# A change to a kernel

A Trainium2 kernel in Tile for eight cores. Each change is traced through the code before it is run; then its result is given, and at the end why.

## The inputs

From the reference program:

~~~python
kernel_name = 'mk_seq_preln_d1_jaxref_r8_90b794'
~~~

The reference program's inputs, by name, type and shape, before any split over the cores:

~~~text
L0_attn_x: bfloat16 [4, 1024, 128]
L0_attn_wq: bfloat16 [128, 128]
L0_attn_w_down: bfloat16 [128, 64]
L0_attn_wk_up: bfloat16 [64, 128]
L0_attn_wv_up: bfloat16 [64, 128]
L0_attn_wo: bfloat16 [128, 128]
L0_ffn_gate_w: bfloat16 [8, 128]
L0_ffn_gate_k: bfloat16 [8, 128, 512]
L0_ffn_up_k: bfloat16 [8, 128, 512]
L0_ffn_down_k: bfloat16 [8, 512, 128]
L0_ffn_sh_gate: bfloat16 [128, 256]
L0_ffn_sh_up: bfloat16 [128, 256]
L0_ffn_sh_down: bfloat16 [256, 128]
~~~

## The kernel

This version passes the check below.

~~~python
import numpy as np
import ml_dtypes
from contextlib import ExitStack
from concourse import mybir, bass
BF = mybir.dt.bfloat16
F32 = mybir.dt.float32
I32 = mybir.dt.int32
ACT = mybir.ActivationFunctionType
ALU = mybir.AluOpType
AX = mybir.AxisListType
B, T, E, H, D = 4, 1024, 128, 16, 8
NE, F, FS = 8, 512, 256
EPS = 1e-5
SCALE = float(1.0 / np.sqrt(D))
SAFE = 70.0
CAP = 104
def _guard_tabs():
    e = np.arange(128)
    hb = (e[:, None] // 8 == e[None, :] // 8).astype(np.float32)
    return np.concatenate([hb, np.ones((128, 1))], axis=1).astype(np.float32)
def _mask_tab():
    q, u, key = np.arange(128)[:, None, None], np.arange(4)[None, :, None], np.arange(T)[None, None, :]
    return np.where(key // 32 <= 8 * u + q // 16, 0.0, -1e30).astype(ml_dtypes.bfloat16)
def _route_tabs():
    p, c = np.arange(128)[:, None], np.arange(128)[None, :]
    t = np.concatenate([p <= c, np.ones((128, 128)), (p == c) - 1.0 / 128, np.arange(1, CAP + 1)[None, :] + 0 * p], axis=1)
    return t.astype(ml_dtypes.bfloat16)
def input_shard_spec():
    return {"L0_attn_x": (("core_a", "core_b"), None, None)}
def _rope():
    inv = 1.0 / 10000.0 ** (np.arange(0, D, 2, dtype=np.float32) / D)
    ang = np.outer(np.arange(T, dtype=np.float32), inv)
    e = np.arange(E)
    cos = np.cos(ang)[:, (e % D) // 2].T
    sin = np.sin(ang)[:, (e % D) // 2].T * np.where(e % 2 == 0, -1.0, 1.0)[:, None]
    return np.stack([cos, sin], axis=1).astype(ml_dtypes.bfloat16)
def _consts():
    c = np.zeros((128, 320), np.float32)
    c[:, 0:128] = np.eye(128)
    key, q = np.arange(128)[:, None], np.arange(64)[None, :]
    c[:, 128:192] = (key // 32) <= (q // 16)
    c[:, 192:256] = c[:, 128:192]
    for h in range(16):
        c[8 * h:8 * h + 8, 256 + h] = 1.0
    return c.astype(ml_dtypes.bfloat16)
def kernel(tc, ins, outs):
    nc = tc.nc
    x, out = ins["L0_attn_x"], outs[0]
    wq, wd = ins["L0_attn_wq"], ins["L0_attn_w_down"]
    wk, wv, wo = ins["L0_attn_wk_up"], ins["L0_attn_wv_up"], ins["L0_attn_wo"]
    gw, gk, uk, dk = ins["L0_ffn_gate_w"], ins["L0_ffn_gate_k"], ins["L0_ffn_up_k"], ins["L0_ffn_down_k"]
    sg, su, sd = ins["L0_ffn_sh_gate"], ins["L0_ffn_sh_up"], ins["L0_ffn_sh_down"]
    ropek_d = nc.inline_tensor(_rope(), name="ropek_tab")
    cst_d = nc.inline_tensor(_consts(), name="cst_tab")
    mt_d = nc.inline_tensor(_mask_tab(), name="mask_tab")
    gt_d = nc.inline_tensor(_guard_tabs(), name="guard_tab")
    rt_d = nc.inline_tensor(_route_tabs(), name="route_tab")
    with tc.sbuf_pool(name="w", bufs=1) as W, tc.sbuf_pool(name="wk", bufs=2) as K, \
            tc.psum_pool(name="ps", bufs=1) as PS, ExitStack() as stack:
        PA = stack.enter_context(tc.psum_pool(name="pa", bufs=1))
        def ps2(name, dtype=F32, shape=None):
            return PA.tile(shape or [128, 1024], dtype, tag="s", bufs=2, name=name)
        def psp(name, dtype=F32, shape=None):
            return PA.tile(shape or [128, 512], dtype, tag="p", bufs=1, name=name)
        def pst(name, dtype=F32, shape=None):
            return PS.tile(shape or [128, 512], dtype, tag="t", bufs=1, name=name)
        epst = W.tile([128, 1], F32, name="epst")
        nc.vector.memset(epst[:], EPS)
        zt = W.tile([128, 512], BF, name="zt")
        nc.vector.memset(zt[:], 0.0)
        wsq = W.tile([128, 1], F32, name="wsq")
        s2_pe = nc.tensor.snap((nc.tensor.partition_id() & 1) * 2)
        s2_dv = nc.vector.snap((nc.vector.partition_id() & 1) * 2)
        xt = W.tile([128, 2, 4, E], BF, name="xt")
        xr = x[0].rearrange("(hh p i) e -> hh p (i e)", i=4, hh=2)
        nc.sync.dma_start(out=xt[:, 0].rearrange("p i e -> p (i e)"), in_=xr[0])
        cst = W.tile([128, 320], BF, name="cst")
        nc.scalar.dma_start(out=cst[:], in_=cst_d[:])
        wd_s = W.tile([E, 64], BF, name="wd_s")
        nc.scalar.dma_start(out=wd_s[:], in_=wd[:])
        nc.sync.dma_start(out=xt[:, 1].rearrange("p i e -> p (i e)"), in_=xr[1])
        wkv_s = W.tile([64, 2, E], BF, name="wkv_s")
        nc.sync.dma_start(out=wkv_s[:, 0], in_=wk[:])
        nc.sync.dma_start(out=wkv_s[:, 1], in_=wv[:])
        nc.scalar.activation(wsq[:], epst[:], ACT.Sqrt, bias=epst[:])
        wq2 = W.tile([E, 2, E], BF, name="wq2")
        nc.sync.dma_start(out=wq2[:, 0], in_=wq[:])
        ropek = W.tile([128, 2, T], BF, name="ropek")
        nc.sync.dma_start(out=ropek[:, :, 0:512], in_=ropek_d[:, :, 0:512])
        nc.sync.dma_start(out=ropek[:, :, 512:], in_=ropek_d[:, :, 512:])
        ropeq = ropek[:].rearrange("e a (r i) -> e a r i", i=4)
        wo_s = W.tile([E, E], BF, name="wo_s")
        nc.sync.dma_start(out=wo_s[:], in_=wo[:])
        rtab = W.tile([128, 384 + CAP], BF, name="rtab")
        nc.sync.dma_start(out=rtab[:], in_=rt_d[:])
        iota = rtab[:, 384:384 + CAP]
        gtab = W.tile([128, 129], F32, name="gtab")
        nc.sync.dma_start(out=gtab[:], in_=gt_d[:])
        gw_s = W.tile([NE, E], BF, name="gw_s")
        nc.sync.dma_start(out=gw_s[:], in_=gw[:])
        sgu_s = W.tile([E, 2, FS], BF, name="sgu_s")
        nc.sync.dma_start(out=sgu_s[:, 0], in_=sg[:])
        nc.sync.dma_start(out=sgu_s[:, 1], in_=su[:])
        sd_s = W.tile([128, 2, E], BF, name="sd_s")
        nc.sync.dma_start(out=sd_s[:], in_=sd[:].rearrange("(p c) d -> p c d", c=2))
        gk_s = W.tile([E, NE, F], BF, name="gk_s")
        uk_s = W.tile([E, NE, F], BF, name="uk_s")
        dk_s = W.tile([128, NE, 4, E], BF, name="dk_s")
        for e0 in range(0, NE, 4):
            nc.sync.dma_start(out=gk_s[:, e0:e0 + 4], in_=gk[e0:e0 + 4].rearrange("n d f -> d n f"))
            nc.sync.dma_start(out=uk_s[:, e0:e0 + 4], in_=uk[e0:e0 + 4].rearrange("n d f -> d n f"))
            nc.sync.dma_start(out=dk_s[:, e0:e0 + 4], in_=dk[e0:e0 + 4].rearrange("n (p c) d -> p n c d", c=4))
        mtab = W.tile([128, 4, T], BF, name="mtab")
        nc.sync.dma_start(out=mtab[:], in_=mt_d[:])
        ident = cst[:, 0:128]
        dmask = cst[:, 128:256]
        hm = W.tile([128, H], F32, name="hm")
        nc.gpsimd.tensor_copy(out=hm[:], in_=cst[:, 256:272])
        va = W.tile([128, 8, H, 9], BF, name="va")
        nc.gpsimd.memset(va[:, :, :, 8:9], 1.0)
        warm = ps2("warm")
        nc.tensor.matmul(warm[:, 0:256], lhsT=zt[:, 0:128], rhs=zt[:, bass.ds(s2_pe, 256)], start=True, stop=True)
        for m in range(2):
            nc.tensor.matmul(warm[:, 512 * m:512 * m + 512], lhsT=zt[:, 0:128], rhs=zt[:], start=True, stop=True)
        wdv = W.tile([128, 1], BF, name="wdv")
        nc.vector.tensor_copy(out=wdv[:], in_=zt[:, bass.ds(s2_dv, 1)])
        def swap_pairs(eng, dst, src):
            d3 = dst.rearrange("k (n two) -> k n two", two=2)
            s3 = src.rearrange("k (n two) -> k n two", two=2)
            for a in range(2):
                if eng is nc.scalar:
                    eng.copy(out=d3[:, :, a], in_=s3[:, :, 1 - a])
                else:
                    eng.tensor_copy(out=d3[:, :, a], in_=s3[:, :, 1 - a])
        swap_pairs(nc.gpsimd, wq2[:, 1], wq2[:, 0])
        mv = W.tile([128, 2, 4, 2], F32, name="mv")
        rs = W.tile([128, 2, 4], F32, name="rs")
        xn = W.tile([128, 2, 4, E], BF, name="xn")
        xnT = W.tile([E, 256, 4], BF, name="xnT")
        xnf = xnT[:].rearrange("e p i -> e (p i)")
        wex = W.tile([128, 1], F32, name="wex")
        st = W.tile([128, 2, 4, 6], F32, name="st")
        def bn_stats(hh, i):
            nc.vector.bn_stats(out=st[:, hh, i], in_=xt[:, hh, i])
        def bn_aggr(hh):
            for i in range(4):
                nc.vector.bn_aggr(out=mv[:, hh, i], in_=st[:, hh, i])
        nb1 = W.tile([128, 2], F32, name="nb1")
        def ln1_norm(hh, i, eng):
            rsc = rs[:, hh, i:i + 1]
            if eng is nc.scalar:
                eng.activation(xn[:, hh, i], xt[:, hh, i], ACT.Identity, scale=rsc, bias=nb1[:, i:i + 1])
            else:
                eng.tensor_scalar(out=xn[:, hh, i], in0=xt[:, hh, i], scalar1=mv[:, hh, i, 0:1], scalar2=rsc,
                                  op0=ALU.subtract, op1=ALU.mult)
        def ln1_transpose(hh, g, ps):
            pt = ps("pt", BF, [128, 1024])
            ptv = pt[:, 0:256].rearrange("e (i p) -> e i p", i=2)
            for i in range(2):
                nc.tensor.transpose(ptv[:, i], xn[:, hh, 2 * g + i], ident)
            return ptv
        def ln1_evac(hh, g, ptv, eng):
            xh = xnf[:, 512 * hh:512 * hh + 512].rearrange("e (p i) -> e p i", i=4)[:, :, 2 * g:2 * g + 2]
            if eng is nc.scalar:
                eng.copy(out=xh, in_=ptv.rearrange("e i p -> e p i"))
            else:
                eng.tensor_copy(out=xh, in_=ptv.rearrange("e i p -> e p i"))
        qm = W.tile([128, 2, H, 256], BF, name="qm")
        qT = W.tile([128, 512], BF, name="qT")
        kT = W.tile([128, T], BF, name="kT")
        def proj_q_mm(hf, ps):
            q_ps = ps("q_ps")
            for a in range(2):
                nc.tensor.matmul(q_ps[:, 256 * a:256 * a + 256], lhsT=wq2[:, a],
                                 rhs=xnT[:, 128 * hf:128 * hf + 128, bass.ds(s2_pe, 2)], start=True, stop=True)
            return q_ps
        def proj_q_mult(hf, q_ps):
            tmp = K.tile([128, 2, 256], BF, name="rtmp")
            nc.vector.tensor_tensor(out=tmp[:].rearrange("e a (r j) -> e a r j", j=2),
                                    in0=q_ps[:, 0:512].rearrange("e (a r j) -> e a r j", a=2, j=2),
                                    in1=ropeq[:, :, 128 * hf:128 * hf + 128, bass.ds(s2_dv, 2)], op=ALU.mult)
            return tmp
        def proj_q_add(hf, tmp):
            nc.vector.tensor_tensor(out=qT[:, 256 * hf:256 * hf + 256], in0=tmp[:, 0], in1=tmp[:, 1], op=ALU.add)
        def proj_q(hf, ps):
            proj_q_add(hf, proj_q_mult(hf, proj_q_mm(hf, ps)))
        def mask_q(hf, h, eng):
            dst, src, sc = qm[:, hf, h], qT[:, 256 * hf:256 * hf + 256], hm[:, h:h + 1]
            if eng is nc.scalar:
                nc.scalar.activation(dst, src, ACT.Copy, scale=sc)
            else:
                eng.tensor_scalar_mul(dst, src, sc)
        def proj_k_mm(lo, n, ps):
            k_ps = ps("k_ps")
            for a in range(2):
                nc.tensor.matmul(k_ps[:, n * a:n * a + n], lhsT=wk2[:, a], rhs=xnf[:, lo:lo + n], start=True, stop=True)
            return k_ps
        def proj_k_mult(lo, n, k_ps):
            tmp = K.tile([128, 2, n], BF, name=f"rtmp{n}")
            nc.vector.tensor_tensor(out=tmp[:], in0=k_ps[:, 0:2 * n].rearrange("e (a n) -> e a n", a=2),
                                    in1=ropek[:, :, lo:lo + n], op=ALU.mult)
            return tmp
        def proj_k_add(lo, n, tmp):
            nc.vector.tensor_tensor(out=kT[:, lo:lo + n], in0=tmp[:, 0], in1=tmp[:, 1], op=ALU.add)
        def proj_k(lo, n, ps):
            proj_k_add(lo, n, proj_k_mult(lo, n, proj_k_mm(lo, n, ps)))
        def proj_v(c, ps):
            v_ps = ps("v_ps")
            for t in (2 * c, 2 * c + 1):
                nc.tensor.matmul(v_ps[:, 128 * (t % 2):128 * (t % 2) + 128], lhsT=xnf[:, 128 * t:128 * t + 128], rhs=wvc[:],
                                 start=True, stop=True)
            nc.vector.tensor_copy(out=va[:, 2 * c:2 * c + 2, :, 0:8],
                                  in_=v_ps[:, 0:256].rearrange("k (t h d) -> k t h d", t=2, d=8))
        def emit_scores(hf, o_ps, pieces):
            s_ps = ps2("s_ps")
            off = 0
            locs = []
            for (pair, t) in pieces:
                q0 = max(0, 64 * t - 256 * hf)
                n = 256 - q0
                for b in range(2):
                    nc.tensor.matmul(s_ps[:, 512 * b + off:512 * b + off + n], lhsT=kT[:, 128 * t:128 * t + 128],
                                     rhs=qm[:, hf, 2 * pair + b, q0:256], start=True, stop=True)
                locs.append((pair, t, off, q0, n))
                off += n
            p_sb = K.tile([128, 2, 512], BF, name="p_sb", bufs=8)
            nc.scalar.activation(p_sb[:, :, 0:off], s_ps[:].rearrange("k (b n) -> k b n", b=2)[:, :, 0:off], ACT.Exp, scale=SCALE)
            def mask():
                dst = [(o, n) for (pair, t, o, q0, n) in locs if t >= 4 * hf]
                if dst:
                    if len(dst) == 4 and dst[1][0] != 128:
                        pd = p_sb[:].rearrange("k b (c n) -> k b c n", n=256)[:, :, :, 0:128]
                        md = dmask
                    else:
                        step = dst[1][0] - dst[0][0]
                        assert all(o == step * k for k, (o, n) in enumerate(dst))
                        pd = p_sb[:].rearrange("k b (c n) -> k b c n", n=step)[:, :, 0:len(dst), 0:64]
                        md = dmask[:, 0:64]
                    sh = [128, 2, pd.shape[2], pd.shape[3]]
                    nc.vector.tensor_tensor(out=pd, in0=pd, in1=md.unsqueeze(1).unsqueeze(1).to_broadcast(sh), op=ALU.mult)
            def av():
                todo = []
                for (pair, t, o, q0, n) in locs:
                    for b in range(2):
                        for m in range(2):
                            c0 = 128 * m - q0
                            if c0 <= -128:
                                continue
                            lo = max(c0, 0)
                            todo.append((lo - c0, m, 2 * pair + b, b, o + lo, t))
                todo.sort(key=lambda z: -z[0])
                return [lambda a=a: one(*a) for a in todo]
            def one(p0, m, h, b, lo, t):
                nc.tensor.matmul(o_ps[p0:128, 144 * m + 9 * h:144 * m + 9 * h + 9], lhsT=p_sb[:, b, lo:lo + 128 - p0],
                                 rhs=va[:, t, h], start=False, stop=False, skip_group_check=True)
            return mask, av
        gwT = W.tile([128, 136], BF, name="gwT")
        rw = W.tile([128, 2, 2, NE], BF, name="rw")
        rwf = W.tile([128, 2, NE], F32, name="rwf")
        xT = W.tile([E, 2, 2, 128], BF, name="xT")
        def router_prep():
            t_ps = psp("gwT_ps", BF, [128, 1024])
            nc.tensor.transpose(t_ps[:, 0:NE], gw_s[:], ident[0:NE, 0:NE])
            nc.tensor.transpose(t_ps[:, 8:136], wo_s[:], ident)
            yield
            nc.vector.tensor_copy(out=gwT[:], in_=t_ps[:, 0:136])
            yield
            for k in range(2):
                r_ps = psp("rw_ps")
                if k == 0:
                    nc.tensor.matmul(r_ps[:, 0:NE], lhsT=rtab[:, 256:384], rhs=gwT[:, 0:NE], start=True, stop=True)
                else:
                    for a in range(2):
                        nc.tensor.matmul(r_ps[:, 0:NE], lhsT=gwT[:, 8:136], rhs=rw[:, 0, a], start=(a == 0), stop=(a == 1))
                yield
                nc.vector.tensor_copy(out=rwf[:, k], in_=r_ps[:, 0:NE])
                nc.vector.tensor_copy(out=rw[:, k, 0], in_=rwf[:, k])
                nc.vector.tensor_tensor(out=rw[:, k, 1], in0=rwf[:, k], in1=rw[:, k, 0], op=ALU.subtract)
                yield
            for hf in range(2):
                x_ps = psp("xT_ps", BF, [128, 1024])
                for j in range(2):
                    nc.tensor.transpose(x_ps[:, 128 * j:128 * j + 128], xt[:, hf, bass.ds(s2_pe + j, 1)], ident)
                yield
                nc.vector.tensor_copy(out=xT[:, hf].rearrange("e j r -> e (j r)"), in_=x_ps[:, 0:256])
                yield
        iota4 = W.tile([128, CAP, 4], BF, name="iota4")
        nc.gpsimd.tensor_copy(out=iota4[:], in_=iota.unsqueeze(2).to_broadcast([128, CAP, 4]))
        x2bs = {}
        cnt2 = W.tile([1, 2, NE], F32, name="cnt2")
        xgs, pTs = {}, {}
        an_all = W.tile([128, 2, 2, H, D], BF, name="an_all")
        xnb_all = W.tile([128, 2, 2, E], BF, name="xnb_all")
        val_all = W.tile([128, 2, 2, NE], F32, name="val_all")
        cw_all = W.tile([128, 2, 2, NE], BF, name="cw_all")
        cmf = W.tile([1, 1], F32, name="cmf")
        cmax = W.tile([1, 1], I32, name="cmax")
        top2 = W.tile([128, 2, 8], F32, name="top2")
        nc.gpsimd.memset(top2[:], 3e38)
        mhalf = W.tile([128, 2], F32, name="mhalf")
        nc.gpsimd.memset(mhalf[:], -0.5)
        memo = {}
        def wt(shape, dtype, name):
            if name not in memo:
                memo[name] = W.tile(shape, dtype, name=name)
            return memo[name]
        def transition(hf, o_ps, mk_y, redo=False):
            cpy = (lambda o, i: nc.scalar.copy(out=o, in_=i)) if hf else (lambda o, i: nc.vector.tensor_copy(out=o, in_=i))
            cpy_act = nc.scalar.copy if hf else nc.vector.tensor_copy
            an, xnb, val, cw = an_all[:, hf], xnb_all[:, hf], val_all[:, hf], cw_all[:, hf]
            if not redo:
                ov = o_ps[:, 0:288].rearrange("p (m h n) -> p m h n", m=2, n=9)
                rden = wt([128, 2, H], F32, name=f"rden{hf}")
                for m in range(2):
                    nc.vector.reciprocal(rden[:, m], ov[:, m, :, 8])
                for m in range(2):
                    nc.vector.tensor_tensor(out=an[:, m], in0=ov[:, m, :, 0:8], in1=rden[:, m].unsqueeze(2).to_broadcast([128, H, D]), op=ALU.mult)
            yield
            aT_ps = pst("aT_ps", BF, [128, 1024])
            for m in range(2):
                nc.tensor.transpose(aT_ps[:, 128 * m:128 * m + 128], an[:, m].rearrange("p h d -> p (h d)"), ident)
            y_ps = mk_y()
            nc.tensor.matmul(y_ps[:, 0:256], lhsT=ident, rhs=xt[:, hf, bass.ds(s2_pe, 2)], start=False, stop=False, skip_group_check=True)
            aT = wt([E, 2, 128], BF, name=f"aT{hf}")
            yield
            nc.vector.tensor_copy(out=aT[:], in_=aT_ps[:, 0:256].rearrange("e (r j) -> e j r", j=2))
            yield
            for j in range(2):
                nc.tensor.matmul(y_ps[:, 128 * j:128 * j + 128], lhsT=aT[:, j], rhs=wo_s[:],
                                 start=False, stop=False, skip_group_check=True)
            lg_ps = pst("lg_ps")
            for j in range(2):
                for k, l in ((1, xT[:, hf, j]), (0, aT[:, j])):
                    for a in range(2):
                        nc.tensor.matmul(lg_ps[:, NE * j:NE * j + NE], lhsT=l, rhs=rw[:, 1 - k, a], start=(k == 1 and a == 0),
                                         stop=(k == 0 and a == 1))
            lg = lg_ps[:, 0:16].rearrange("p (j n) -> p j n", j=2)
            yield
            st2 = wt([128, 2, 6], F32, name=f"st2{hf}")
            mv2 = wt([128, 2, 2], F32, name=f"mv2{hf}")
            top = wt([128, 2, 8], F32, name=f"top{hf}")
            pick = wt([128, 2, NE], F32, name=f"pick{hf}")
            sel = wt([128, 2, NE], BF, name=f"sel{hf}")
            z = wt([128, 2, NE], F32, name=f"z{hf}")
            th = wt([128, 2, NE], F32, name=f"th{hf}")
            ex = wt([128, 2, NE], F32, name=f"ex{hf}")
            r = wt([128, 2], F32, name=f"r{hf}")
            v = wt([128, 2], F32, name=f"v{hf}")
            nb2 = wt([128, 2], F32, name=f"nb2{hf}")
            for j in range(2):
                nc.vector.bn_stats(out=st2[:, j], in_=y_ps[:, 128 * j:128 * j + 128])
            for j in range(2):
                nc.vector.max(out=top[:, j], in_=lg[:, j])
            for j in range(2):
                nc.vector.bn_aggr(out=mv2[:, j], in_=st2[:, j])
            nc.gpsimd.tensor_scalar_add(v[:], mv2[:, :, 1], EPS)
            if hf:
                nc.gpsimd.tensor_scalar_mul(nb2[:], mv2[:, :, 0], -1.0)
            nc.gpsimd.tensor_tensor(out=r[:], in0=v[:], in1=mhalf[:], op=ALU.pow)
            if hf:
                nc.gpsimd.tensor_tensor(out=nb2[:], in0=nb2[:], in1=r[:], op=ALU.mult)
            nc.vector.tensor_copy(out=top2[:, :, 0:2], in_=top[:, :, 0:2])
            nc.vector.tensor_tensor(out=z[:], in0=top[:, :, 0:1].to_broadcast([128, 2, NE]), in1=lg, op=ALU.subtract)
            for j in range(2):
                nc.vector.match_replace(out=pick[:, j], in_to_replace=top2[:, j], in_values=lg[:, j], imm_value=3e38)
            nc.gpsimd.tensor_tensor(out=z[:], in0=z[:], in1=r[:].unsqueeze(2).to_broadcast([128, 2, NE]), op=ALU.mult)
            nc.vector.tensor_scalar(out=sel[:], in0=pick[:], scalar1=1e38, scalar2=None, op0=ALU.is_ge)
            yield
            pos_ps = pst("pos_ps")
            nc.tensor.matmul(pos_ps[:, 0:NE], lhsT=rtab[:, 0:128], rhs=sel[:, 0], start=True, stop=True)
            for j in range(2):
                nc.tensor.matmul(pos_ps[:, NE:2 * NE], lhsT=rtab[:, 128 - 128 * j:256 - 128 * j], rhs=sel[:, j],
                                 start=(j == 0), stop=(j == 1))
            for j in range(2):
                nc.tensor.matmul(pos_ps[0:1, 16:16 + NE], lhsT=rtab[:, 128:129], rhs=sel[:, j], start=(j == 0), stop=(j == 1))
            for j in range(2):
                if hf:
                    nc.scalar.activation(xnb[:, j], y_ps[:, 128 * j:128 * j + 128], ACT.Identity, scale=r[:, j:j + 1], bias=nb2[:, j:j + 1])
                else:
                    nc.vector.tensor_scalar(out=xnb[:, j], in0=y_ps[:, 128 * j:128 * j + 128], scalar1=mv2[:, j, 0:1], scalar2=r[:, j:j + 1],
                                            op0=ALU.subtract, op1=ALU.mult)
            yield
            vg = wt([128, 2, NE], BF, name=f"vg{hf}")
            nc.vector.tensor_tensor(out=vg[:], in0=pos_ps[:, 0:16].rearrange("p (j n) -> p j n", j=2), in1=sel[:], op=ALU.mult)
            nc.vector.tensor_copy(out=cnt2[:, hf], in_=pos_ps[0:1, 16:16 + NE])
            pm = wt([128, 2, 2, CAP, 4], BF, name=f"pm{hf}")
            def onehot(g):
                for j in range(2):
                    nc.vector.tensor_tensor(out=pm[:, g, j], in0=iota4[:], in1=vg[:, j, 4 * g:4 * g + 4].unsqueeze(1).to_broadcast([128, CAP, 4]),
                                            op=ALU.is_equal)
            def pick_of(j, n):
                return pm[:, n // 4, j, :, n % 4]
            onehot(0)
            nc.gpsimd.tensor_copy(out=val, in_=vg[:])
            if hf and not redo:
                nc.vector.reduce_max(out=cmf[:], in_=cnt2[:].rearrange("o h n -> o (h n)"), axis=AX.X)
                nc.vector.tensor_tensor(out=cmax[:], in0=cmf[:], in1=cntf[:], op=ALU.add)
            yield
            nc.scalar.activation(th[:], z[:], ACT.Tanh, scale=0.5)
            num = wt([128, 2, NE], F32, name=f"num{hf}")
            nc.gpsimd.tensor_scalar_add(z[:], th[:], 1.0)
            nc.gpsimd.tensor_scalar(out=num[:], in0=th[:], scalar1=-1.0, scalar2=1.0, op0=ALU.mult, op1=ALU.add)
            xg = wt([E, NE, CAP], BF, name=f"xg{hf}")
            pT = wt([CAP, NE, 256], BF, name=f"pT{hf}")
            def gather(g):
                xg_ps = pst("xg_ps")
                for j in range(2):
                    nc.tensor.matmul(xg_ps[:, 0:4 * CAP], lhsT=xnb[:, j], rhs=pm[:, g, j].rearrange("p s n -> p n s"),
                                     start=(j == 0), stop=(j == 1))
                return xg_ps
            x2b = wt([E, 256], BF, name=f"x2b{hf}")
            den = wt([128, 2], F32, name=f"den{hf}")
            dg = wt([128, 2, NE, 128], BF, name=f"dg{hf}")
            x2bs[hf], xgs[hf], pTs[hf] = x2b, xg, pT
            if hf or not redo:
                xg_ps = gather(0)
                yield
                cpy(xg[:, 0:4].rearrange("e n s -> e (n s)"), xg_ps[:, 0:4 * CAP])
            onehot(1)
            nc.vector.reciprocal(z[:], z[:])
            nc.gpsimd.tensor_tensor(out=ex[:], in0=num[:], in1=z[:], op=ALU.mult)
            nc.gpsimd.tensor_tensor(out=pick[:], in0=sel[:], in1=ex[:], op=ALU.mult)
            yield
            if hf or not redo:
                xg_ps = gather(1)
                yield
                cpy(xg[:, 4:8].rearrange("e n s -> e (n s)"), xg_ps[:, 0:4 * CAP])
            nc.vector.reduce_sum(out=den[:], in_=ex[:], axis=AX.X)
            nc.vector.reciprocal(den[:], den[:])
            nc.gpsimd.tensor_tensor(out=cw, in0=pick[:], in1=den[:].unsqueeze(2).to_broadcast([128, 2, NE]), op=ALU.mult)
            for g in range(2):
                for j in range(2):
                    nc.gpsimd.tensor_tensor(out=dg[:, j, 4 * g:4 * g + 4], in0=ident.unsqueeze(1).to_broadcast([128, 4, 128]),
                                            in1=cw[:, j, 4 * g:4 * g + 4].unsqueeze(2).to_broadcast([128, 4, 128]), op=ALU.mult)
            yield
            x2_ps = pst("x2_ps", BF, [128, 1024])
            for j in range(2):
                nc.tensor.transpose(x2_ps[:, 128 * j:128 * j + 128], xnb[:, j], ident)
            yield
            cpy(x2b[:], x2_ps[:, 0:256])
            yield
            if redo:
                return
            for g in range(4):
                pT_ps = pst("pT_ps")
                for n in range(2):
                    for j in range(2):
                        nc.tensor.matmul(pT_ps[0:CAP, 256 * n + 128 * j:256 * n + 128 * j + 128], lhsT=pick_of(j, 2 * g + n),
                                         rhs=dg[:, j, 2 * g + n], start=True, stop=True)
                yield
                (nc.vector.tensor_copy if g % 2 else cpy_act)(out=pT[:, 2 * g:2 * g + 2].rearrange("s n t -> s (n t)"), in_=pT_ps[0:CAP, 0:512])
                yield
        sgv = sgu_s[:].rearrange("d g (p c) -> d g c p", c=2)
        gkv = gk_s[:].rearrange("d n (p c) -> d n c p", c=4)
        ukv = uk_s[:].rearrange("d n (p c) -> d n c p", c=4)
        class Unit:
            def __init__(self, hf, n):
                self.hf, self.n, self.y = hf, n, ys[hf]
                self.w = 512 if n < 0 else 4 * CAP
                self.done = 0
                self.before_if = hf == 0 and n < 0
                self.sl = K.tile([128, 512], BF, name="sl", bufs=3)
                self.a = K.tile([128, 512], BF, name="a", bufs=3)
            def live(self):
                if self.done == 0:
                    return [self.a[:]]
                return [self.yw[:]] if self.done == 1 and self.n >= 0 else []
            def up(self, k, ps=None):
                if ps is None:
                    ps = PF.tile([128, 512], F32, tag="f", bufs=4, name=f"f{k}")
                if k == 0:
                    self.p0 = ps
                else:
                    self.p1 = ps
                for c in range(2 if self.n < 0 else 4):
                    if self.n < 0:
                        o, w, rhs = ps[:, 256 * c:256 * c + 256], sgv[:, k, c], x2bs[self.hf][:]
                    else:
                        o, w, rhs = ps[:, CAP * c:CAP * c + CAP], (gkv, ukv)[k][:, self.n, c], xgs[self.hf][:, self.n]
                    nc.tensor.matmul(o, lhsT=w, rhs=rhs, start=True, stop=True)
            def silu(self):
                nc.scalar.activation(self.sl[:, 0:self.w], self.p0[:, 0:self.w], ACT.Silu)
            def mult(self):
                nc.vector.tensor_tensor(out=self.a[:, 0:self.w], in0=self.p1[:, 0:self.w], in1=self.sl[:, 0:self.w], op=ALU.mult)
            def down(self, k):
                if k == 0 and self.n >= 0:
                    self.yo = (PF if self.n % 2 else PS).tile([128, 512], F32, tag="yo" if self.n % 2 else "y", bufs=1, name="yo")[0:CAP, 0:128]
                if k == 1:
                    self.done = 1
                if self.n < 0:
                    for j in range(2):
                        nc.tensor.matmul(self.y[:, 128 * j:128 * j + 128], lhsT=self.a[:, 256 * k + 128 * j:256 * k + 128 * j + 128],
                                         rhs=sd_s[:, k], start=False, stop=False, skip_group_check=True)
                    return
                for c in (2 * k, 2 * k + 1):
                    nc.tensor.matmul(self.yo, lhsT=self.a[:, CAP * c:CAP * c + CAP], rhs=dk_s[:, self.n, c],
                                     start=(c == 0), stop=(c == 3), skip_group_check=True)
            def evac(self):
                if self.n >= 0:
                    self.yw = K.tile([CAP, 128], BF, name="yw", bufs=8)
                    nc.scalar.copy(out=self.yw[:], in_=self.yo)
            def combine(self):
                self.done = 2
                if self.n >= 0:
                    for j in range(2):
                        nc.tensor.matmul(self.y[:, 128 * j:128 * j + 128], lhsT=pTs[self.hf][:, self.n, 128 * j:128 * j + 128],
                                         rhs=self.yw[:], start=False, stop=False, skip_group_check=True)
        LAG = 6
        NU = 9
        units, todo = [], []
        def unit(p):
            units.append(Unit(p // NU, p % NU if p % NU < NE else -1))
            return units[p]
        def early_up(p):
            ps = ps2("fu")
            u = unit(p)
            for k in range(2):
                u.up(k, ps[:, 512 * k:512 * k + 512])
        def ffn_step(i):
            p, k = divmod(i, 2)
            def at(d):
                q = (i - d) // 2
                return units[q] if (i - d) % 2 == 0 and 0 <= q < len(units) else None
            if 2 <= p < 2 * NU:
                (units[p] if k else unit(p)).up(k)
            for d, f in ((1, "silu"), (2, "mult"), (LAG, 0), (LAG + 1, 1), (LAG + 1, "evac")):
                u = at(d)
                if u is None:
                    continue
                if isinstance(f, int):
                    u.down(f)
                elif f != "mult" or not u.before_if:
                    getattr(u, f)()
                if f == "silu" and u.before_if:
                    u.mult()
                if f == "evac":
                    todo.append((max(i + 2, HOLD), u))
            for _ in range(2):
                if todo and todo[0][0] <= i:
                    todo.pop(0)[1].combine()
        def one_pass(hf, n):
            vs = K.tile([128, 2, 1], F32, name="ovs", bufs=1)
            cs = K.tile([128, 2, 1], BF, name="ocs", bufs=1)
            p2 = K.tile([128, 2, CAP], BF, name="op2", bufs=1)
            x2 = K.tile([E, CAP], BF, name="ox2", bufs=1)
            sl = K.tile([128, 4, CAP], BF, name="osl", bufs=1)
            a = K.tile([128, 4, CAP], BF, name="oa", bufs=1)
            t2 = K.tile([CAP, 256], BF, name="ot2", bufs=1)
            w2 = K.tile([CAP, 1], F32, name="ow2", bufs=1)
            yw = K.tile([CAP, 128], BF, name="oyw", bufs=1)
            nc.vector.tensor_copy(out=vs[:], in_=val_all[:, bass.ds(hf, 1), :, bass.ds(n, 1)])
            nc.vector.tensor_copy(out=cs[:], in_=cw_all[:, bass.ds(hf, 1), :, bass.ds(n, 1)])
            for j in range(2):
                nc.vector.tensor_scalar(out=p2[:, j], in0=iota, scalar1=vs[:, j], scalar2=None, op0=ALU.is_equal)
            ps = pst("ov_x")
            for j in range(2):
                nc.tensor.matmul(ps[:, 0:CAP], lhsT=xnb_all[:, bass.ds(hf, 1), j], rhs=p2[:, j], start=(j == 0), stop=(j == 1))
            nc.vector.tensor_copy(out=x2[:], in_=ps[:, 0:CAP])
            for k, wv in enumerate((gkv, ukv)):
                ps = pst(f"ov_f{k}")
                for c in range(4):
                    nc.tensor.matmul(ps[:, CAP * c:CAP * c + CAP], lhsT=wv[:, bass.ds(n, 1), c], rhs=x2[:], start=True, stop=True)
                pv = ps[:, 0:4 * CAP].rearrange("p (c s) -> p c s", c=4)
                if k == 0:
                    nc.scalar.activation(sl[:], pv, ACT.Silu)
                else:
                    nc.vector.tensor_tensor(out=a[:], in0=pv, in1=sl[:], op=ALU.mult)
            ps = pst("ov_t")
            for j in range(2):
                nc.tensor.matmul(ps[0:CAP, 128 * j:128 * j + 128], lhsT=p2[:, j], rhs=ident, start=True, stop=True)
            for j in range(2):
                nc.tensor.matmul(ps[0:CAP, 256:257], lhsT=p2[:, j], rhs=cs[:, j], start=(j == 0), stop=(j == 1))
            nc.vector.tensor_copy(out=t2[:], in_=ps[0:CAP, 0:256])
            nc.vector.tensor_copy(out=w2[:], in_=ps[0:CAP, 256:257])
            ps = pst("ov_y")
            for c in range(4):
                nc.tensor.matmul(ps[0:CAP, 0:128], lhsT=a[:, c], rhs=dk_s[:, bass.ds(n, 1), c], start=(c == 0), stop=(c == 3))
            nc.vector.tensor_scalar_mul(yw[:], ps[0:CAP, 0:128], w2[:])
            for j in range(2):
                nc.tensor.matmul(memo["yy"][:, bass.ds(hf * 256 + 128 * j, 128)], lhsT=t2[:, 128 * j:128 * j + 128], rhs=yw[:],
                                 start=False, stop=False, skip_group_check=True)
        ovw = out[:].rearrange("b (hf p s j) e -> hf p b (s j e)", hf=2, p=128, s=2)
        def send(hf, y_ps):
            mine = W.tile([128, 256], BF, name=f"mine{hf}")
            every = W.tile([128, 8, 256], BF, name=f"every{hf}")
            nc.vector.tensor_copy(out=mine[:], in_=y_ps[:, 0:256])
            with tc.collective(replica_groups=[list(range(8))], shared_outs=[every[:]], sems=1) as cc:
                (recv,) = cc.sems
                cc.remote_dma_broadcast_einops(every[:], mine[:], remote_sem=recv, repeat="R p f -> S p R f")
                cc.wait_inc(recv, 16, acquire=[every[:]])
            ev = every[:].rearrange("p (b s) f -> p b (s f)", s=2)
            for b in range(2):
                eng = nc.scalar if (hf == 1 and b == 1) else nc.sync
                eng.dma_start(out=ovw[hf][:, 2 * b:2 * b + 2], in_=ev[:, 2 * b:2 * b + 2])
        def masks(hf, lo, hi, eng=nc.vector):
            if eng is nc.gpsimd:
                sh = [128, hi - lo, 256]
                eng.tensor_tensor(out=qm[:, hf, lo:hi], in0=qT[:, 256 * hf:256 * hf + 256].unsqueeze(1).to_broadcast(sh),
                                  in1=cst[:, 256 + lo:256 + hi].unsqueeze(2).to_broadcast(sh), op=ALU.mult)
                return
            for h in range(lo, hi):
                mask_q(hf, h, eng)
        MANUAL = {mybir.EngineType.PE, mybir.EngineType.DVE, mybir.EngineType.Activation}
        oB = PS.tile([128, 512], F32, tag="o", bufs=1, name="oB")
        oA = PS.tile([128, 512], F32, tag="y", bufs=1, name="oA")
        def keep_warm(n):
            for _ in range(n):
                nc.tensor.matmul(oA[:, 0:128], lhsT=zt[:, 0:128], rhs=zt[:, 0:128], start=True, stop=True, skip_group_check=True)
        with tc.manual_schedule(engines=MANUAL):
            for i in range(4):
                bn_stats(0, i)
            bn_aggr(0)
            for i in range(3):
                bn_stats(1, i)
            wdT_ps = ps2("wdT_ps", BF, [128, 2048])
            nc.tensor.transpose(wdT_ps[0:64, 0:128], wd_s[:], ident)
            wdT = W.tile([64, E], BF, name="wdT")
            sd = W.tile([128, 2, 4], F32, name="sd")
            nc.scalar.activation(sd[:, 0], mv[:, 0, :, 1], ACT.Sqrt, bias=epst[:])
            nc.scalar.copy(out=wdT[:], in_=wdT_ps[0:64, 0:128])
            wc_ps = ps2("wc_ps")
            nc.tensor.matmul(wc_ps[:, 0:256], lhsT=wdT[:], rhs=wkv_s[:].rearrange("l a e -> l (a e)"), start=True, stop=True)
            nc.tensor.matmul(oB[:, 0:288], lhsT=zt[:, 0:128], rhs=zt[:, 0:288], start=True, stop=False, skip_group_check=True)
            nc.vector.reciprocal(rs[:, 0], sd[:, 0])
            wk2 = W.tile([E, 2, E], BF, name="wk2")
            wvc = W.tile([E, E], BF, name="wvc")
            nc.scalar.copy(out=wk2[:, 0], in_=wc_ps[:, 0:128])
            swap_pairs(nc.scalar, wk2[:, 1], wc_ps[:, 0:128])
            for i in range(3):
                ln1_norm(0, i, nc.vector)
            ln1_norm(0, 3, nc.gpsimd)
            pt0 = ln1_transpose(0, 0, psp)
            pt1 = ln1_transpose(0, 1, pst)
            keep_warm(5)
            ln1_evac(0, 0, pt0, nc.scalar)
            bn_stats(1, 3)
            ln1_evac(0, 1, pt1, nc.vector)
            bn_aggr(1)
            nc.scalar.copy(out=wvc[:], in_=wc_ps[:, 128:256])
            nc.scalar.activation(sd[:, 1], mv[:, 1, :, 1], ACT.Sqrt, bias=epst[:])
            nc.scalar.activation(wex[:], sd[:, 1, 0:1], ACT.Exp, scale=-1.0)
            q_ps = proj_q_mm(0, ps2)
            k_ps = proj_k_mm(0, 128, ps2)
            keep_warm(13)
            qt = proj_q_mult(0, q_ps)
            kt = proj_k_mult(0, 128, k_ps)
            proj_q_add(0, qt)
            proj_k_add(0, 128, kt)
            masks(0, 0, 2)
            nc.vector.reciprocal(rs[:, 1], sd[:, 1])
            masks(0, 2, 3)
            nc.vector.scalar_tensor_tensor(out=nb1[:], in0=mv[:, 1, 0:2, 0], scalar=-1.0, in1=rs[:, 1, 0:2], op0=ALU.mult, op1=ALU.mult)
            masks(0, 3, 4, nc.scalar)
            ln1_norm(1, 0, nc.scalar)
            ln1_norm(1, 1, nc.scalar)
            masks(0, 12, 14, nc.gpsimd)
            masks(0, 14, 16, nc.gpsimd)
            ln1_norm(1, 2, nc.gpsimd)
            ln1_norm(1, 3, nc.gpsimd)
        ys = {}
        def mk_y(hf):
            def f():
                if hf == 0:
                    if "yy" not in memo:
                        memo["yy"] = PS.tile([128, 512], F32, tag="o", bufs=1, name="yy")
                    nc.tensor.matmul(memo["yy"][:], lhsT=zt[:, 0:128], rhs=zt[:], start=True, stop=False, skip_group_check=True)
                ys[hf] = memo["yy"][:, 256 * hf:256 * hf + 256]
                return ys[hf]
            return f
        mxq = W.tile([128, 1], F32, name="mxq")
        mxk = W.tile([128, 2], F32, name="mxk")
        gfl = W.tile([128, 2], F32, name="gfl")
        cnt = W.tile([1, 1], I32, name="cnt")
        cntf = W.tile([1, 1], F32, name="cntf")
        def absmax(dst, src):
            nc.vector.tensor_reduce(out=dst, in_=src, axis=AX.X, op=ALU.max, apply_absolute_value=True)
        def guard_bound():
            absmax(mxk[:, 1:2], kT[:, 512:1024])
            nc.vector.tensor_tensor(out=mxk[:, 0:1], in0=mxk[:, 0:1], in1=mxk[:, 1:2], op=ALU.max)
            nc.vector.tensor_tensor(out=gfl[:, 0:1], in0=mxk[:, 0:1], in1=mxq[:], op=ALU.mult)
            yield
            b_ps = psp("b_ps")
            nc.tensor.matmul(b_ps[:, 0:1], lhsT=gtab[:, 0:128], rhs=gfl[:, 0:1], start=True, stop=True)
            nc.vector.tensor_scalar(out=gfl[:, 1:2], in0=b_ps[:, 0:1], scalar1=SCALE, scalar2=SAFE, op0=ALU.mult, op1=ALU.is_le)
            yield
            c_ps = psp("c_ps")
            nc.tensor.matmul(c_ps[0:1, 0:1], lhsT=gfl[:, 1:2], rhs=gtab[:, 128:129], start=True, stop=True)
            nc.vector.tensor_copy(out=cnt[:], in_=c_ps[0:1, 0:1])
            nc.vector.tensor_scalar(out=cntf[:], in0=c_ps[0:1, 0:1], scalar1=-1024.0, scalar2=131072.0, op0=ALU.mult, op1=ALU.add)
        def safe_head(h, f, m):
            sv = K.tile([128, 1024], F32, name="sv", bufs=1)
            sp = K.tile([128, 1024], BF, name="sp", bufs=1)
            pT = K.tile([128, 1024], BF, name="pTs", bufs=1)
            mx = K.tile([128, 1], F32, name="smx", bufs=1)
            rd = K.tile([128, 1], F32, name="srd", bufs=1)
            for c in range(0, T, 512):
                s_ps = pst("ss_ps")
                nc.tensor.matmul(s_ps[:], lhsT=qm[:, bass.ds(f, 1), bass.ds(h, 1), bass.ds(m * 128, 128)], rhs=kT[:, c:c + 512],
                                 start=True, stop=True)
                nc.vector.tensor_tensor(out=sv[:, c:c + 512], in0=s_ps[:], in1=mtab[:, bass.ds(f * 2 + m, 1), c:c + 512], op=ALU.add)
            nc.vector.reduce_max(out=mx[:], in_=sv[:], axis=AX.X)
            nc.vector.tensor_scalar_mul(mx[:], mx[:], -SCALE)
            nc.scalar.activation(sp[:], sv[:], ACT.Exp, scale=SCALE, bias=mx[:])
            pT_ps = pst("pTs_ps", BF, [128, 1024])
            for t in range(8):
                nc.tensor.transpose(pT_ps[:, 128 * t:128 * t + 128], sp[:, 128 * t:128 * t + 128], ident)
            nc.vector.tensor_copy(out=pT[:], in_=pT_ps[:])
            o_ps = pst("so_ps")
            for t in range(8):
                nc.tensor.matmul(o_ps[:, 0:9], lhsT=pT[:, 128 * t:128 * t + 128], rhs=va[:, t, bass.ds(h, 1)], start=(t == 0), stop=(t == 7))
            nc.vector.reciprocal(rd[:], o_ps[:, 8:9])
            nc.vector.tensor_scalar_mul(an_all[:, bass.ds(f, 1), bass.ds(m, 1), bass.ds(h, 1)], o_ps[:, 0:8].unsqueeze(1).unsqueeze(1).unsqueeze(1), rd[:])
        def shared_slow(hf):
            sl = K.tile([128, 512], BF, name="ssl", bufs=1)
            a = K.tile([128, 512], BF, name="ssa", bufs=1)
            for k in range(2):
                ps = pst(f"sh{k}")
                for c in range(2):
                    nc.tensor.matmul(ps[:, 256 * c:256 * c + 256], lhsT=sgv[:, k, c], rhs=x2bs[hf][:], start=True, stop=True)
                if k == 0:
                    nc.scalar.activation(sl[:], ps[:], ACT.Silu)
                else:
                    nc.vector.tensor_tensor(out=a[:], in0=ps[:], in1=sl[:], op=ALU.mult)
            for c in range(2):
                for j in range(2):
                    nc.tensor.matmul(ys[hf][:, 128 * j:128 * j + 128], lhsT=a[:, 256 * c + 128 * j:256 * c + 128 * j + 128],
                                     rhs=sd_s[:, c], start=False, stop=False, skip_group_check=True)
        engs = mybir.ALL_ENGINES
        trB = transition(0, oB, mk_y(0))
        gb = guard_bound()
        tiles = [(0, oB, [(2 * g, 0), (2 * g + 1, 0)]) for g in range(4)]
        tiles += [(0, oB, [(2 * g, 3), (2 * g, 1), (2 * g + 1, 3), (2 * g + 1, 1)]) for g in range(4)]
        tiles += [(0, oB, [(4 * g + k, 2) for k in range(4)]) for g in range(2)]
        NT0 = len(tiles)
        tiles += [(1, oA, [(p, 0), (p, 1)]) for p in range(8)] + [(1, oA, [(p, 2), (p, 3)]) for p in range(6)]
        tiles += [(1, oA, [(2 * g, 4), (2 * g + 1, 4)]) for g in range(2)]
        tiles += [(1, oA, [(2 * g, 6), (2 * g + 1, 6), (4 + g, 4)]) for g in range(4)]
        tiles += [(1, oA, [(2 * g, 7), (2 * g, 5), (2 * g + 1, 7), (2 * g + 1, 5)]) for g in range(4)]
        tiles += [(1, oA, [(p, 2), (p, 3)]) for p in range(6, 8)]
        NT = len(tiles)
        fin, avq = [], []
        stepsB = (2, 4, 4, 6, 6, 8, 9, 11, 11, 13, 13, 15, 15, 19, 19, 20, 20, 21, 21, 22, 22)
        stepsR = (0, 0, 1, 1, 3, 3, 4, 4, 5, 5)
        rp = router_prep()
        def hook0(g):
            if g == 0:
                masks(0, 4, 8)
            if g == 1:
                masks(0, 8, 12)
                proj_k(128, 256, psp)
            if g == 2:
                proj_v(0, pst)
                proj_k(384, 128, psp)
            if g == 3:
                proj_v(1, pst)
            if g == 4:
                memo["pt0"] = ln1_transpose(1, 0, pst)
                ln1_evac(1, 0, memo["pt0"], nc.vector)
            if g == 5:
                memo["pt1"] = ln1_transpose(1, 1, psp)
                ln1_evac(1, 1, memo["pt1"], nc.vector)
            if g == 6:
                proj_q(1, psp)
                for p in (3, 5, 7):
                    masks(1, 2 * p, 2 * p + 2, nc.gpsimd)
            if g == 7:
                masks(1, 0, 2)
            if g == 8:
                masks(1, 2, 4)
            if g == 9:
                nc.tensor.matmul(oA[:, 0:288], lhsT=zt[:, 0:128], rhs=zt[:, 0:288], start=True, stop=False, skip_group_check=True)
        def hook1(i):
            if i in (0, 1, 2):
                masks(1, 4 * i + 4, 4 * i + 6)
            for _ in range(stepsB.count(i)):
                next(trB, None)
            for _ in range(stepsR.count(i)):
                next(rp, None)
            if i in (10, 14):
                proj_k(768 if i == 14 else 512, 256, psp)
            if i in (12, 15):
                proj_v(3 if i == 15 else 2, psp)
            if i == 7:
                absmax(mxk[:, 0:1], kT[:, 0:512])
            if i == 16:
                absmax(mxq[:], qT[:])
            if i in (17, 18, 23):
                next(gb, None)
        with tc.manual_schedule(engines=MANUAL):
            for g in range(NT + 3):
                if g < NT:
                    fin.append(emit_scores(*tiles[g]))
                if 0 <= g - 2 < NT:
                    fin[g - 2][0]()
                if g == NT:
                    early_up(0)
                if 0 <= g - 3:
                    avq += fin[g - 3][1]()
                    n = len(avq) if g >= NT - 1 or g == NT0 + 2 else 10
                    for f in avq[:n]:
                        f()
                    avq = avq[n:]
                hook0(g) if g < NT0 else hook1(g - NT0)
            early_up(1)
        stack.close()
        PF = stack.enter_context(tc.psum_pool(name="pf", bufs=1, reuse_waits="tile"))
        trA = transition(1, oA, mk_y(1))
        IF = 2 * NU
        HOLD = 15
        NI = 4 * NU + LAG + 2
        stepsA = (1, 6, 6, 8, 8, 12, 12, 14, 14, 16, 16, 17, 17, 20, 20, 24, 24, 28, 28, 32, 32)
        def hook(i):
            for _ in range(stepsA.count(i)):
                next(trA, None)
        with tc.manual_schedule(engines=MANUAL):
            for i in range(1, IF):
                hook(i)
                ffn_step(i)
            flag = nc.values_load(cmax[:], engines=engs, min_val=0, max_val=1 << 20)
        with tc.If(flag > CAP, preferred_fallthrough_block=True):
            nok = nc.values_load(cnt[:], engines=engs, min_val=0, max_val=128)
            with tc.If(nok < 128):
                with tc.For_i(0, H, hint_engines=()) as h:
                    with tc.For_i(0, 2, hint_engines=()) as f:
                        with tc.For_i(0, 2, hint_engines=()) as m:
                            safe_head(h, f, m)
                for hf in range(2):
                    for _ in transition(hf, None, mk_y(hf), redo=True):
                        pass
                shared_slow(0)
                nc.vector.tensor_scalar_add(val_all[:, 0], val_all[:, 0], float(CAP))
                for u in units:
                    for t in u.live():
                        nc.vector.memset(t, 0.0)
            with tc.For_i(0, -(-256 // CAP), hint_engines=()):
                nc.vector.tensor_scalar_add(val_all[:], val_all[:], -float(CAP))
                with tc.For_i(0, 2, hint_engines=()) as hf:
                    with tc.For_i(0, NE, hint_engines=()) as n:
                        one_pass(hf, n)
        with tc.manual_schedule(engines=MANUAL):
            for i in range(IF, NI):
                hook(i)
                ffn_step(i)
                if i == IF + LAG:
                    send(0, ys[0])
            send(1, ys[1])
~~~

## The check

Each version is built for the chip and then run in the instruction-level simulator with its race detector on. The run must end, and the outputs must be finite and agree with the reference within bounds. A version can fail by a data race, a semaphore race, a deadlock, NaN or inf, wrong values, a read of memory that it has not written, or a refusal by the build. The simulator fills memory that was never written with NaN and refuses most reads of bytes that still belong to an earlier tile. Tile gives a tile its slot at its first write; tiles of one tag take their slots in the order in which the code first writes them, while other ready work may be reordered; a deadlock over slots is found when the kernel is built. The race detector takes semaphore waits and drains, with what follows from them, as order. Queue order serves between TensorE's matmuls and transposes, except in the row-tile case below; on another engine it does not order a compute instruction's write after an earlier compute instruction's read, whatever the distance. It also counts as data races, when nothing orders them, two engines on one PSUM bank and 32-partition quadrant, reads included; two matmuls from different row tiles of one tiling mode into one bank and quadrant; and two Pool instructions in which different Q7 cores both read or both write the same 16 partitions, the cores being counted from each operand's start partition. A wait on an engine's compute instruction covers its earlier compute instructions. Most reads of SBUF or PSUM bytes last written under another tensor's name are refused, padding included.

## Change 1, to the kernel above

~~~diff
--- before.py
+++ after.py
@@ -512,17 +512,21 @@
             units.append(Unit(p // NU, p % NU if p % NU < NE else -1))
             return units[p]
         def early_up(p):
-            ps = ps2("fu")
+            if p == 0:
+                banks = psp("fu0")[:], pst("fu1")[:]
+            else:
+                ps = ps2("fu")
+                banks = ps[:, 0:512], ps[:, 512:1024]
             u = unit(p)
             for k in range(2):
-                u.up(k, ps[:, 512 * k:512 * k + 512])
+                u.up(k, banks[k])
         def ffn_step(i):
             p, k = divmod(i, 2)
             def at(d):
                 q = (i - d) // 2
                 return units[q] if (i - d) % 2 == 0 and 0 <= q < len(units) else None
-            if 2 <= p < 2 * NU:
-                (units[p] if k else unit(p)).up(k)
+            for q, kk in ((2, 0), (2, 1)) if i == 1 else ((p, k),) if 3 <= p < 2 * NU else ():
+                (units[q] if kk else unit(q)).up(kk)
             for d, f in ((1, "silu"), (2, "mult"), (LAG, 0), (LAG + 1, 1), (LAG + 1, "evac")):
                 u = at(d)
                 if u is None:
@@ -792,8 +796,8 @@
                     fin.append(emit_scores(*tiles[g]))
                 if 0 <= g - 2 < NT:
                     fin[g - 2][0]()
-                if g == NT:
-                    early_up(0)
+                if g in (NT, NT + 2):
+                    early_up((g - NT) // 2)
                 if 0 <= g - 3:
                     avq += fin[g - 3][1]()
                     n = len(avq) if g >= NT - 1 or g == NT0 + 2 else 10
@@ -801,21 +805,21 @@
                         f()
                     avq = avq[n:]
                 hook0(g) if g < NT0 else hook1(g - NT0)
-            early_up(1)
         stack.close()
         PF = stack.enter_context(tc.psum_pool(name="pf", bufs=1, reuse_waits="tile"))
         trA = transition(1, oA, mk_y(1))
         IF = 2 * NU
         HOLD = 15
         NI = 4 * NU + LAG + 2
-        stepsA = (1, 6, 6, 8, 8, 12, 12, 14, 14, 16, 16, 17, 17, 20, 20, 24, 24, 28, 28, 32, 32)
+        stepsA = (1, 2, 2, 4, 5, 9, 9, 12, 12, 14, 14, 16, 16, 20, 20, 24, 24, 28, 28, 32, 32)
         def hook(i):
             for _ in range(stepsA.count(i)):
                 next(trA, None)
         with tc.manual_schedule(engines=MANUAL):
             for i in range(1, IF):
+                ffn_step(i) if i == 1 else None
                 hook(i)
-                ffn_step(i)
+                ffn_step(i) if i > 1 else None
             flag = nc.values_load(cmax[:], engines=engs, min_val=0, max_val=1 << 20)
         with tc.If(flag > CAP, preferred_fallthrough_block=True):
             nok = nc.values_load(cnt[:], engines=engs, min_val=0, max_val=128)
~~~

### Trace

1. The hunks in order.
- `early_up`: for p == 0 the two banks become `psp("fu0")` (pool PA, tag "p", bufs=1) and `pst("fu1")` (pool PS, tag "t", bufs=1). For p == 1 one two-bank `ps2("fu")` stays (tag "s", bufs=2).
- `u.up(k, banks[k])`: unit 0 has `p0` = fu0 and `p1` = fu1.
- `ffn_step`: both ups of unit 2 move to i == 1. From p = 3 on, ups are as before.
- Attention loop: `early_up(0)` at g = NT, `early_up(1)` at g = NT + 2. The trailing `early_up(1)` is gone.
- `stepsA`: still 21 entries, now 1, 2, 2, 4, 5, 9, 9, 12, 12, 14, 14, 16, 16, 20, ...
- Driver loop: at i = 1 `ffn_step` precedes `hook`. At i > 1 `hook(i)` still precedes `ffn_step(i)`.

2. Loop sizes. NT0 = 4+4+2 = 10 and NT = 10+8+6+2+4+4+2 = 36. g runs 0 to 38, so `early_up(0)` is at g = 36 and `early_up(1)` at g = 38. Does any earlier user still hold "p" or "t" at g = 36? There hook1 gets i = 26. `stepsB` ends at 22, `stepsR` at 5, and `gb` steps at 17, 18 and 23. `transition(0)` has 13 + 8 = 21 yields against 21 entries, so its last `pT_ps` is copied at i = 22. `c_ps` is read by `cnt` and `cntf` at i = 23. Both slots have finished readers when fu0 and fu1 are first written.

3. Are the operands legal? Expert unit 0 writes 4 × 104 = 416 fp32 columns per bank, below 512. `xgs[0]` was filled by `trB` before g = 36. The slices `psp(...)[:]` and `pst(...)[:]` support the later `self.p0[:, 0:self.w]`. Nothing here is refused.

4. Does unit 2 at i = 1 collide with unit 1's "fu"? Tag "s" tiles: warm, wdT_ps, wc_ps, q_ps and k_ps are indices 0 to 4, the 36 score tiles are 5 to 40, and fu is 41. With two slots in turn, fu sits in slot 1 and the last score tile in slot 0. PA has 4 + 1 banks, PF has 4 "f" + 1 "yo". If PF takes PA's banks in the same order, unit 2's f0 and f1 fall in slot 0, whose last reader is the exp at g = 35. Unit 3's ups at i = 6 and 7 reach slot 1 after unit 1's silu at 3 and mult at 4. The exact PF placement is not in the printed lines, but nothing so far shows a cycle.

5. When are fu0 and fu1 read? The table is `((1, "silu"), (2, "mult"), ...)`. At i = 1, `at(1)` gives q = 0, so unit 0's silu reads fu0 on ScalarE. At i = 2, `at(2)` gives q = 0, so `u.mult()` runs for unit 0 and reads `self.p1` = fu1 on VectorE. Could the mult have come early through `if f == "silu" and u.before_if: u.mult()`? `before_if` needs n < 0, and unit 0 has n = 0, so no. The last access to fu1 is therefore the mult in `ffn_step(2)`.

6. Who takes tag "t" next? Run `trA` by its entries. The one entry at 1 runs reciprocals and `an`, up to the first yield, with no `pst`. There are two entries at 2. The first makes `aT_ps = pst("aT_ps", ...)`, transposes into it, opens y and adds `xt`, then yields. The second issues `nc.vector.tensor_copy(out=aT[:], in_=aT_ps...)`. Both are in `hook(2)`, which the driver calls before `ffn_step(2)`.

7. What does that order mean for the slot? Tag "t" has bufs=1, so the first transpose into `aT_ps` needs fu1 released, and a release depends on all accessors of the tile, the VectorE mult of unit 0 among them. The block is `tc.manual_schedule(engines=MANUAL)`, with PE, DVE and Activation in MANUAL, so these engines are taken to keep the written order. VectorE's order around i = 2 is:
 - `an` multiplies (hook 1)
 - aT copy (hook 2)
 - unit 0 mult (ffn_step 2)

 The aT copy waits for the PE transposes. The transposes wait for fu1's release. The release waits for unit 0's mult, which stands behind the aT copy on VectorE. That is a cycle of three.

8. Could something break it? Swapping order at i = 1 moves only unit 0's silu ahead of hook(1); the mult stays at i = 2 because the driver has `ffn_step(i) if i > 1 else None` after `hook(i)`. A second "t" slot would break it, but `pst` has `bufs=1`. Reordering by the scheduler would let the ready mult pass the copy, but the manual block covers DVE. The Trainium skill does not say how manual order is kept; it does say that the VectorE queue is strict FIFO, so once emitted in written order the mult cannot overtake. In the code before the change fu lay in tag "s" and the first `aT_ps` came at 6, so no such cycle existed.

9. The remaining places. `cmax` is written in segment 7, now at i = 9, before `values_load` at the end of i = 17. Entries up to i = 17 number 13, as before, so `x2b` is copied before the If and no "t" tile stays half used across it. `xg1` is complete at i = 14, ahead of unit 9's up at 18. Unit 0's `yo` in tag "y" comes at i = 6, after `oA`'s last read in hook(1). These all close.

10. Weighing. One fault stands: the single "t" slot is wanted by `aT_ps` before the instruction that frees fu1, and that instruction is queued behind a reader of `aT_ps` on the same engine. It depends on no timing and would meet the slot-deadlock check at build, before any simulation. The only doubt is whether the manual block really pins VectorE's order. The forecast is a deadlock.

Verdict before the run: it deadlocks (chance of passing: 6 in 100).

### Result

The version deadlocked.

~~~text
concourse.bass_interp.DeadlockException: Deadlock detected!
Core 0, ins I-1190, BassTilePoolBoundary (release boundary of pool pa) from kernel.py::808 deadlocked waiting for instruction I-1233, InstTensorTensor from kernel.py::484 to complete in instruction I-1190
Core 0, ins I-1190, BassTilePoolBoundary (release boundary of pool pa) from kernel.py::808 deadlocked waiting for instruction I-2220, BassTileRelease from test.py::544 to start in instruction I-1190
Core 0, ins I-1191, BassTilePoolBoundary (alloc boundary of pool pf) from kernel.py::809 deadlocked waiting for instruction I-1190, BassTilePoolBoundary (release boundary of pool pa) from kernel.py::808 to start in instruction I-1191
Core 0, ins I-1199, InstMatmult from kernel.py::480 deadlocked waiting for instruction I-1191, BassTilePoolBoundary (alloc boundary of pool pf) from kernel.py::809 to complete in instruction I-1199
Core 0, ins I-1200, InstMatmult from kernel.py::480 deadlocked waiting for instruction I-1191, BassTilePoolBoundary (alloc boundary of pool pf) from kernel.py::809 to complete in instruction I-1200
Core 0, ins I-1200, InstMatmult from kernel.py::480 deadlocked waiting for instruction I-1199, InstMatmult from kernel.py::480 to start in instruction I-1200
Core 0, ins I-1201, InstMatmult from kernel.py::480 deadlocked waiting for instruction I-1200, InstMatmult from kernel.py::480 to start in instruction I-1201
Core 0, ins I-1201, InstMatmult from kernel.py::480 deadlocked waiting for instruction I-1199, 
~~~

## Trying a fix

The release boundary of pa, I-1190, waits for a mult (line 484), I-1233; only unit 1's mult, in ffn_step(4), reads a pa tile that late, its "fu". The pf boundary I-1191 waits for I-1190, and the up matmuls I-1199 on wait for I-1191; the message is cut after that. `if i == 1` puts unit 2's ups on TensorE before the aT_ps transposes of hook(2). Unit 1's mult stands on VectorE behind the aT copy, which needs those transposes: a cycle. Step 7's separate cycle holds too, through fu1 and unit 0's mult. A repair must put the transposes before the first pf write, and, with fu1 kept in the one-slot tag "t" and the aT copy on VectorE, unit 0's mult before the aT copy. Ups at i == 3 and ffn_step(2) before hook(2) give both and keep the early stepsA.

~~~diff
--- before.py
+++ after.py
@@ -526,5 +526,5 @@
                 q = (i - d) // 2
                 return units[q] if (i - d) % 2 == 0 and 0 <= q < len(units) else None
-            for q, kk in ((2, 0), (2, 1)) if i == 1 else ((p, k),) if 3 <= p < 2 * NU else ():
+            for q, kk in ((2, 0), (2, 1)) if i == 3 else ((p, k),) if 3 <= p < 2 * NU else ():
                 (units[q] if kk else unit(q)).up(kk)
             for d, f in ((1, "silu"), (2, "mult"), (LAG, 0), (LAG + 1, 1), (LAG + 1, "evac")):
@@ -818,7 +818,7 @@
         with tc.manual_schedule(engines=MANUAL):
             for i in range(1, IF):
-                ffn_step(i) if i == 1 else None
+                ffn_step(i) if i <= 2 else None
                 hook(i)
-                ffn_step(i) if i > 1 else None
+                ffn_step(i) if i > 2 else None
             flag = nc.values_load(cmax[:], engines=engs, min_val=0, max_val=1 << 20)
         with tc.If(flag > CAP, preferred_fallthrough_block=True):
~~~

VectorE now runs unit 0's mult, the aT copy, then unit 1's mult; TensorE runs the transposes, then unit 2's ups, then the lg matmuls. Neither mult needs a later TensorE instruction, so both cycles open. Unit 2's silu at 5 follows its ups at 3, and the four "f" slots suffice. The risk is a boundary that also holds the transposes, though I-1199 names I-1191 only as awaited to complete, or a hidden fault in pool placement. Chance of passing: 84 in 100.

The patched version passed the check.

The pass bears out that the two reorderings together cure both cycles; neither was run alone, and the patched version was not run on a chip. It gives up unit 2's matmuls ahead of the transposes, at i = 1, but keeps them at 3 and keeps the new `stepsA`. "A repair must put the transposes before the first pf write" is too strong: both multiplies written ahead of the `aT` copy would open the cycles too.

## Why change 1 failed

A tile of `pf` waits for the boundary of the whole of `pa`, so for its last reader in any queue; the printed chain shows this. The one "t" slot obeys the narrower rule: it waits for its own tile's last reader. Before the change unit 2 began at i = 4 and the `aT` copy came at 6, so both multiplies ran free.

On a chip. The build stops while the instructions are being ordered, so no program exists and nothing reaches a chip.

The trace in hindsight. The forecast was right, but its cause is only part of it: steps 6 and 7 decided on the "t" cycle, which the code supports, while the printed chain runs through the pool boundary.

Step 4's "nothing so far shows a cycle" is false: unit 2's banks wait for all of `pa`, unit 1's multiply at i = 4 included, not just for slot 0's exp at g = 35. It rested on a guess about `pf` placement. Step 10's "One fault stands" is false: there are two. Step 8's "moves only unit 0's silu ahead of hook(1)" is false: `ffn_step(1)` also carries unit 2's eight matmuls, though `hook(1)` itself holds no TensorE work. Step 6's "opens y" is false for this half, without effect: `mk_y(1)` only takes a slice of `yy`, which `mk_y(0)` opened. The counts of 21 entries, 13 of them by i = 17, and index 41 for `fu` recount correctly.

The result settles that the order is kept firmly enough to deadlock. Unit 2's ups stand before the transposes on TensorE, so the pool cycle stops that engine before it reaches the "t" wait. The patched version has neither.

To carry over. When a tile of a new PSUM pool is written earlier under a manual schedule, list every last reader of the old pool, and check that none is queued behind work that waits for an instruction placed after that write on the writing engine.
